# A change to a kernel

A Trainium2 kernel in raw Bass. Each change is traced through the code before it is run; then its result is given, and at the end why.

## The inputs

The reference program's inputs, by name, type and shape:

~~~text
x: float32 [16, 256, 512]
ctx_2048: float32 [16, 256, 512]
L0_attn_Wq: float32 [512, 512]
L0_attn_bq: float32 [512]
L0_attn_Wk: float32 [512, 512]
L0_attn_bk: float32 [512]
L0_attn_Wv: float32 [512, 512]
L0_attn_bv: float32 [512]
L0_attn_Wo: float32 [512, 512]
L0_attn_bo: float32 [512]
L0_attn_slopes: float32 [16]
L0_xattn_ssm_kernel: float32 [32, 512]
L0_xattn_D: float32 [32]
L0_ffn_router_gate: float32 [8, 512]
L0_ffn_expert_gate_up: float32 [8, 512, 512]
L0_ffn_expert_down: float32 [8, 256, 512]
~~~

## The kernel

This version passes the check below. Parts that the changes do not touch are left out, as marked.

~~~python
from contextlib import ExitStack
import concourse.bass as bass
from concourse import mybir
F32 = mybir.dt.float32
F32R = mybir.dt.float32r
BF16 = mybir.dt.bfloat16
I32 = mybir.dt.int32
U32 = mybir.dt.uint32
ALU = mybir.AluOpType
ACT = mybir.ActivationFunctionType
AX_X = mybir.AxisListType.X
P = 128
# ... lines 13 to 17 left out
def wait_apart(engine, semaphore, value, passed):
    engine.wait_ge(semaphore, value)
    engine.sem_inc(passed, 1)
# ... lines 21 to 33 left out
        last = pool.tensor_tensor(out, out, scratch, ALU.mult)
# ... lines 35 to 38 left out
def build_decoder(nc, x, ctx_t, wq_t, bq, wk_t, bk, wv_t, bv, wo_t, bo, slopes,
                  ssm_kernel, ssm_d, router_t, gate_up, down, out):
    B, T, E = x.shape
    H = slopes.shape[0]
    DH = E // H
    TT = T // P
    EC = E // P
    NT = B * TT
    HPC = P // DH
    Q_SCALE = DH ** -0.5
    SH = ssm_kernel.shape[0]
# ... lines 50 to 55 left out
    with ExitStack() as whole:
        def sem(name):
            return whole.enter_context(nc.semaphore(name))
        def sbuf(name, shape, dt=F32, scope=whole):
            return scope.enter_context(nc.sbuf_tensor(name, shape, dt))
        def psum(name, shape, scope):
            return scope.enter_context(nc.psum_tensor(name, shape, F32))
        passed = sem("passed")
# ... lines 64 to 84 left out
        kernel_pad = nc.dram_tensor("kernel_pad", [SH, P + E], F32)
# ... lines 86 to 93 left out
        with ExitStack() as scope:
            def sb(name, shape, dt=F32):
                return sbuf(name, shape, dt, scope)
            WEIGHT_BUFS = 2
            wq, wk, wv = [[sb(f"{name}_{part}", [P, EC, E], F32R) for part in ("hi", "lo")]
                          for name in ("wq", "wk", "wv")]
            xn_t = [sb(f"xn_t_{part}", [P, EC, T], F32R) for part in ("hi", "lo")]
            q_hi, q_lo, k_hi, k_lo = [sb(name, [P, EC, T], F32R) for name in ("q_hi", "q_lo", "k_hi", "k_lo")]
            x_in = [sb(f"x_in{i}", [P, TT, E]) for i in range(2)]
            xn = sb("xn", [P, TT, E])
            x1_stats_of = sb("x1_stats_of", [P, TT, 6])
            x1_moments_of = sb("x1_moments_of", [P, TT, 2])
            stats = sb("stats", [P, TT, 6])
            moments = sb("moments", [P, TT, 2])
            rstd = sb("rstd", [P, TT])
            x_mid = [sb(f"x_mid{i}", [P, TT, E]) for i in range(2)]
# ... lines 110 to 116 stand in the diff
            dist_neg = sb("dist_neg", [P, T + P])
            alibi = [sb(f"alibi{i}", [P, T + P]) for i in range(2)]
            kernel_row = sb("kernel_row", [SH, P + E])
            d_col = sb("d_col", [SH, 1])
            q_stack = sb("q_stack", [3 * DH, HPC, EC, T], F32R)
            k_stack = sb("k_stack", [3 * DH, HPC, EC, T], F32R)
            v = [sb(f"v{i}", [P, TT, E]) for i in range(2)]
# ... lines 124 to 136 left out
            o_norm = sb("o_norm", [P, HPC, T])
            o_t = [sb(f"o_t_{part}", [P, EC, T], F32R) for part in ("hi", "lo")]
# ... lines 139 to 148 left out
            small_load = sem("small_load")
            kernel_store = sem("kernel_store")
# ... lines 151 to 155 left out
            kernel_ready = sem("kernel_ready")
            stats_ready = sem("stats_ready")
            moments_ready = sem("moments_ready")
            rstd_ready = sem("rstd_ready")
            rstd_step = sem("rstd_step")
            xn_ready = sem("xn_ready")
            bias_added = sem("bias_added")
            xt_done = sem("xt_done")
            xt_kept = sem("xt_kept")
            q_done = sem("q_done")
            q_kept = sem("q_kept")
            k_done = sem("k_done")
            k_kept = sem("k_kept")
            v_done = sem("v_done")
            v_kept = sem("v_kept")
            inv_spread = sem("inv_spread")
            inv_kept = sem("inv_kept")
            inv_wide_ready = sem("inv_wide_ready")
            o_hi_kept = sem("o_hi_kept")
            o_lo_kept = sem("o_lo_kept")
            wo_done = sem("wo_done")
            x1_ready = sem("x1_ready")
            x1_stats = sem("x1_stats")
            x1_aggregated = sem("x1_aggregated")
            x1_moments = sem("x1_moments")
            x1_rstd_step = sem("x1_rstd_step")
            scores_ready = sem("scores_ready")
# ... lines 183 to 188 left out
            o_kept = sem("o_kept")
            def after(k, par):
                return (k, 1) if par == 0 else (k + 1, 0)
            def before(k, par):
                return (k, 0) if par == 1 else (k - 1, 1)
            def batch(k, par):
                return k * 2 + par
# ... lines 196 to 215 stand in the diff
                def load_x(k, par):
                    b = batch(k, par)
                    if not (isinstance(k, int) and k == 0):
                        sp.wait_ge(xn_ready, b * TT - TT)
                        sp.wait_ge(bias_added, b * TT - TT)
                    sp.dma_start(x_in[par][:], x_tiles[:, ds(b * TT, TT), :]).then_inc(x_load[par], 16)
                def store_x1(k, par):
                    b = batch(k, par)
                    sp.wait_ge(x1_ready, b * TT + TT)
                    sp.dma_start(x1_tiles[:, ds(b * TT, TT), :], x_mid[par][:]).then_inc(x1_stored[par], 16)
# ... lines 226 to 228 left out
                for src in (wq_t, wk_t, wv_t, wo_t):
                    for half in range(2):
                        if n >= WEIGHT_BUFS:
                            sp.wait_ge(w_ready, n + 1 - WEIGHT_BUFS)
                        if src is wo_t:
                            by_quad = src.rearrange("(c r d) f -> c d r f", c=EC, r=HPC)
                            for c in range(EC):
                                sp.dma_start(w_in[n % WEIGHT_BUFS][c * DH:c * DH + DH, :, :],
                                             by_quad[c][:, 2 * half:2 * half + 2, :]).then_inc(w_load[n % WEIGHT_BUFS], 16)
                        else:
                            sp.dma_start(w_in[n % WEIGHT_BUFS][:],
                                         src.rearrange("(h c p) f -> h p c f", h=2, p=P)[half])\
                                .then_inc(w_load[n % WEIGHT_BUFS], 16)
# ... lines 242 to 257 stand in the diff
                    sp.wait_ge(stack_load[r], B * STACK_LOADS)
                for par in range(2):
                    sp.wait_ge(x1_stored[par], GB // 2 * 16)
# ... lines 261 to 263 left out
                for par in range(2):
                    store_x1(B // 2 - 1, par)
                for par in range(2):
                    sp.wait_ge(x1_stored[par], B // 2 * 16)
                sp.wait_ge(kernel_store, 16)
            @block.gpsimd
            def _(pool):
# ... lines 271 to 275 left out
                pool.memset(kernel_row[:, 0:P], 0.0).then_inc(kernel_ready, 1)
# ... lines 277 to 279 left out
                def rstd_of(k, par):
                    wait_apart(pool, moments_ready, batch(k, par) * TT + TT, passed)
                    reciprocal_sqrt(pool, rstd[:], moments[:, :, 1], var_eps[:, 0:TT], newton[:, 0:TT], rstd_step,
# ... lines 283 to 313 stand in the diff
                    if not is_first(k, par):
                        wait_apart(pool, inv_spread, b * 2, passed)
                    for tt in range(TT):
# ... lines 317 to 332 stand in the diff
                reciprocal_sqrt(pool, all_rstd[:, 0:GT], all_moments[:, 0:GT, 1], var_eps[:, 0:GT], newton[:, 0:GT],
# ... lines 334 to 345 stand in the diff
                                last = pe.transpose(ps_proj[:, half, c * T + tt * P:c * T + tt * P + P],
# ... lines 347 to 356 stand in the diff
                    for e in range(EC):
                        for w_part, x_part in PARTS:
                            last = pe.matmul(ps_proj[:, half, c * T:c * T + T], w[w_part][:, e, f * P:f * P + P],
                                             xn_t[x_part][:, e, :], start=(e == 0 and w_part == x_part == 0),
                                             stop=(e == EC - 1 and w_part == 1))
                    if c == 1:
                        last.then_inc(done, 1)
                def token_rows(rows, w, tt, piece):
                    for e in (2 * piece, 2 * piece + 1):
                        for x_part, w_part in PARTS:
                            last = pe.matmul(ps_proj[:, tt, :], rows[x_part][:, e, tt * P:tt * P + P], w[w_part][:, e, :],
# ... lines 368 to 393 stand in the diff
                def scores(k, par, h):
                    b = batch(k, par)
                    r, c = h // EC, h % EC
                    if c == 0:
                        pe.wait_ge(stack_load[r], b * STACK_LOADS + STACK_LOADS)
                    if not is_first(k, par, h):
                        pe.wait_ge(max_ready, head(k, par, h) - 1)
# ... lines 401 to 403 left out
                    last.then_inc(scores_ready, 1)
                def probs_transposes(k, par, h):
                    pe.wait_ge(probs_ready, head(k, par, h) + 1)
# ... lines 407 to 413 left out
                def pv(k, par, r):
                    b = batch(k, par)
                    if r == 0:
                        pe.wait_ge(v_kept, b * TT + TT)
                    if r % 2 == 0 and not is_first(k, par):
                        pe.wait_ge(o_kept, b * 2 - 1 + r // 2)
                    for parity in range(2):
                        pe.wait_ge(probs_t_kept[parity], b * (H // 2) + (r + 1) * (HPC // 2))
                    for jt in range(TT):
                        for c in range(EC):
                            h = r * EC + c
                            features = slice(HEADS[h] * DH, HEADS[h] * DH + DH)
# ... lines 426 to 498 stand in the diff
                        f = 2 * half + c
                        dve.wait_ge(q_kept, n + (2 + c))
                        dve.scalar_tensor_tensor(q_lo[:, f, :], ps_proj[:, half, c * T:c * T + T], bq_col[:, f:f + 1],
                                                 q_hi[:, f, :], ALU.add, ALU.subtract).then_inc(q_kept, 1)
                def keep_k_lo(k, par, half):
                    n = batch(k, par) * (2 * EC) + half * 4
                    for c in range(2):
                        f = 2 * half + c
# ... lines 507 to 515 stand in the diff
                    dve.tensor_scalar(alibi[h % 2][:], dist_neg[:], slope_scaled[:, HEADS[h]:HEADS[h] + 1], None,
                                      ALU.mult).then_inc(alibi_ready, 1)
                def score_max(k, par, h):
                    g = head(k, par, h)
                    if not is_first(k, par, h):
                        dve.wait_ge(probs_ready, g - 1)
                    dve.wait_ge(alibi_ready, g + 1)
                    wait_apart(dve, scores_ready, g + 1, passed)
# ... lines 524 to 528 left out
                def keep_probs_t(k, par, h):
                    g = head(k, par, h)
                    dve.wait_ge(probs_t_ready, g + 1)
                    if not (is_first(k, par) and h < 2 * EC):
                        dve.wait_ge(pv_ready, quad(k, par, h // EC) - 1)
                    dve.tensor_copy(probs_t[h % (2 * HPC)][:], ps_probs_t[h % 2][:]).then_inc(probs_t_kept[h % 2], 1)
                def invert_sums(k, par):
                    b = batch(k, par)
                    dve.wait_ge(probs_ready, b * H + H)
                    dve.reciprocal(inv_sum[:], row_sum[par][:]).then_inc(inv_ready, 1)
                def normalise_o(k, par):
                    b = batch(k, par)
                    for half in range(2):
                        dve.wait_ge(pv_ready, b * HPC + 2 * half + 2)
                        dve.wait_ge(inv_kept, b * 2 + (half + 1))
# ... lines 544 to 576 stand in the diff
                            score_max(*nxt, 0)
                        if h + 2 < H:
# ... lines 579 to 611 stand in the diff
                def split_lo(n):
                    w, half = halves[n]
# ... lines 614 to 628 stand in the diff
                dve.wait_ge(alibi_step, 2)
                dve.tensor_tensor(dist_neg[:], dist_neg[:], dist[:], ALU.min).then_inc(alibi_step, 1)
                dve.tensor_scalar(slope_scaled[:], slope_row[:], 1 / Q_SCALE, None, ALU.mult).then_inc(alibi_step, 1)
                dve.tensor_tensor(kernel_row[:, P:P + 1], kernel_row[:, P:P + 1], d_col[:],
                                  ALU.add).then_inc(kernel_ready, 2)
                for half in range(2):
                    keep_q_lo(0, 0, half)
                split_lo(4)
# ... lines 637 to 644 stand in the diff
                head_alibi(0, 0, 0)
                head_alibi(0, 0, 1)
                score_max(0, 0, 0)
                dve.wait_ge(free_rows_store, 16)
                steps(dve, step)
                last = (B // 2 - 1, 1)
                if H - 1 in VECTOR_HEADS:
                    keep_probs_t(*last, H - 1)
                invert_sums(*last)
                normalise_o(*last)
# ... lines 655 to 670 stand in the diff
                        for r in range(HPC):
                            act.wait_ge(stack_load[r], batch(k, par) * STACK_LOADS)
                    if half:
                        act.wait_ge(q_kept, batch(k, par) * (2 * EC) + 4)
                    for c in range(2):
                        f = 2 * half + c
                        act.activation(q_hi[:, f, :], ps_proj[:, half, c * T:c * T + T], ACT.Identity,
                                       bias=bq_col[:, f:f + 1]).then_inc(q_kept, 1)
                def keep_k_hi(k, par, half):
                    act.wait_ge(k_done, batch(k, par) * 2 + (half + 1))
                    if half == 0 and not is_first(k, par):
                        for r in range(HPC):
                            act.wait_ge(stack_load[r], batch(k, par) * STACK_LOADS)
                    if half:
                        act.wait_ge(k_kept, batch(k, par) * (2 * EC) + 4)
                    for c in range(2):
                        f = 2 * half + c
                        act.activation(k_hi[:, f, :], ps_proj[:, half, c * T:c * T + T], ACT.Identity,
                                       bias=bk_col[:, f:f + 1]).then_inc(k_kept, 1)
                def exponentials(k, par, h):
# ... lines 691 to 694 left out
                    for tt in range(TT):
                        last = act.activation(probs[h % 2][:, tt, :], neg_scores[h % 2][:, tt, :], ACT.Exp,
                                              bias=neg_max[par][:, h, tt:tt + 1], scale=-1.0,
                                              accum_out=row_sum[par][:, tt, h:h + 1])
                    last.then_inc(probs_ready, 1)
                def keep_probs_t(k, par, h):
                    g = head(k, par, h)
                    act.wait_ge(probs_t_ready, g + 1)
                    if not (is_first(k, par) and h < 2 * EC):
                        act.wait_ge(pv_ready, quad(k, par, h // EC) - 1)
                    act.activation(probs_t[h % (2 * HPC)][:], ps_probs_t[h % 2][:], ACT.Copy).then_inc(probs_t_kept[h % 2], 1)
                def keep_inverses(k, par):
                    for half in range(2):
                        act.wait_ge(inv_spread, batch(k, par) * 2 + (half + 1))
# ... lines 709 to 719 stand in the diff
                            keep_probs_t(*prev, H - 1)
                        if h and h - 1 not in VECTOR_HEADS:
                            keep_probs_t(k, par, h - 1)
                        if h + 1 < H:
# ... lines 724 to 744 stand in the diff
                def split_hi(n):
                    w, half = halves[n]
                    act.wait_ge(w_load[n % WEIGHT_BUFS], n // WEIGHT_BUFS * 16 + (EC * 16 if w is wo else 16))
                    act.activation(w[0][:, 2 * half:2 * half + 2, :], w_in[n % WEIGHT_BUFS][:], ACT.Copy)\
# ... lines 749 to 764 stand in the diff
                act.wait_ge(w_ready, 8)
                act.wait_ge(free_rows_store, 16)
                act.wait_ge(alibi_step, 4)
                steps(act, step)
                if H - 1 not in VECTOR_HEADS:
                    keep_probs_t(B // 2 - 1, 1, H - 1)
                keep_inverses(B // 2 - 1, 1)
# ... lines 772 to 781 left out
            def sb(name, shape, dt=F32):
                return sbuf(name, shape, dt, scope)
# ... lines 784 to 861 left out
                def x_transposes(g, k, par):
                    n = k * 2 + (par + g * GB)
                    pe.wait_ge(c_xn, n * TT + TT)
                    pe.wait_ge(c_xt_kept, n + (1 - 2 + XT_START))
                    for c in range(EC):
                        for tt in range(TT):
                            last = pe.transpose(ps_y[par][:, c, tt * P:tt * P + P], xn_g[par][:, tt, c * P:c * P + P],
                                                ident[:])
                    last.then_inc(c_xt_done, 1)
# ... lines 871 to 920 left out
                def normalise(g, k, par):
                    n = k * 2 + (par + g * GB)
                    dve.wait_ge(c_xt_done, n + (1 - 2 + XT_DONE_START))
                    for tt in range(TT):
                        t = n * TT + tt
                        dve.tensor_scalar(xn_g[par][:, tt, :], row(x_res, t), all_moments[:, ds(t, 1), 0], all_rstd[:, ds(t, 1)],
                                          ALU.subtract, ALU.mult).then_inc(c_xn, 1)
# ... lines 928 to 987 left out
            def sb(name, shape, dt=F32):
                return sbuf(name, shape, dt, scope)
# ... lines 990 to 1539 left out
def kernel(x, ctx_2048, L0_attn_Wq, L0_attn_bq, L0_attn_Wk, L0_attn_bk, L0_attn_Wv, L0_attn_bv,
# ... lines 1541 to 1545 left out
    B, T, E = x.shape
# ... lines 1547 to 1570 left out
~~~

## The check

Each version is built for the chip and then run in the instruction-level simulator with its race detector on. The run must end, and the outputs must be finite and agree with the reference within bounds. A version can fail by a data race, a semaphore race, a deadlock, NaN or inf, wrong values, a read of memory that it has not written, or a refusal by the build. The simulator fills memory that was never written with NaN and refuses most reads of bytes that still belong to an earlier tile.

## Change 1, to the kernel above

~~~diff
--- before.py
+++ after.py
@@ -110,7 +110,7 @@
             wo = [sb(f"wo_{part}", [P, EC, E], F32R) for part in ("hi", "lo")]
             bq_col = sb("bq_col", [P, EC])
             bk_col = sb("bk_col", [P, EC])
-            bv_row = sb("bv_row", [P, E])
+            bv_col = sb("bv_col", [P, HPC])
             bo_row = sb("bo_row", [P, E])
             slope_row = sb("slope_row", [P, H])
             slope_scaled = sb("slope_scaled", [P, H])
@@ -196,20 +196,27 @@
             def head(k, par, h):
                 return k * (2 * H) + (par * H + h)
             HEADS = [c * HPC + r for r in range(HPC) for c in range(EC)]
-            INV_SLOT, NORM_SLOT = 1, 2
-            O_SLOTS, Q_SLOTS, K_SLOTS, V_SLOTS = (4, 5, 5, 6), (7, 8, 8, 9), (9, 10, 10, 11), (12, 13, 14, 15)
-            VECTOR_HEADS = (1, 5, 9, 13)
+            SPREAD_SLOT, NORM_SLOT, O_LO_SLOT = 1, 2, 4
+            Q_SLOTS, K_SLOTS, O_SLOTS, V_SLOTS = (3, 4, 5, 6), (7, 8, 9, 10), (11, 11, 12, 12), (13, 14, 14, 15)
+            X1_SLOTS = (13, 14)
+            BIAS_SLOT, STATS_SLOTS, RSTD_SLOT, XN_SLOTS = 1, (6, 7), 7, (11, 12)
+            VECTOR_HEADS = (2, 6, 15)
             STACK_LOADS = 6 * 16
+            SMALL_LOADS = 10
+            def after_next(k, par):
+                return k + 1, par
             def quad(k, par, r):
                 return batch(k, par) * HPC + r
             def is_first(k, par, h=0):
                 return isinstance(k, int) and k == 0 and par == 0 and h < 2
             def steps(eng, emit):
-                emit(0, 0, False, True)
-                with eng.Fori(0, B // 2 - 1) as k:
-                    emit(k, 1, True, True)
-                    emit(k + 1, 0, True, True)
-                emit(B // 2 - 1, 1, True, False)
+                emit(0, 0, False, True, True)
+                with eng.Fori(0, B // 2 - 2) as k:
+                    emit(k, 1, True, True, True)
+                    emit(k + 1, 0, True, True, True)
+                emit(B // 2 - 2, 1, True, True, True)
+                emit(B // 2 - 1, 0, True, True, False)
+                emit(B // 2 - 1, 1, True, False, False)
             block = scope.enter_context(nc.Block())
             @block.sync
             def _(sp):
@@ -242,16 +249,30 @@
                         n += 1
                 sp.wait_ge(free_row_step, 2)
                 sp.dma_start(row_table.rearrange("(p k) c -> p k c", p=P), free_rows[:]).then_inc(free_rows_store, 16)
-                load_x(1, 0)
-                load_x(1, 1)
-                sp.wait_ge(kernel_ready, 3)
-                sp.dma_start(kernel_pad[:, :], kernel_row[:]).then_inc(kernel_store, 16)
-                with sp.Fori(2, B // 2) as k:
-                    for par in range(2):
-                        store_x1(k - 2, par)
-                        load_x(k, par)
-                for par in range(2):
-                    store_x1(B // 2 - 2, par)
+                def stack(k, par, r, q_part):
+                    sp.wait_ge(q_kept if q_part else k_kept, batch(k, par) * (2 * EC) + 2 * EC)
+                    if not is_first(k, par):
+                        sp.wait_ge(scores_ready, head(k, par, r * EC) + EC - H)
+                    to, parts = (q_stack, (q_hi, q_lo, q_hi)) if q_part else (k_stack, (k_hi, k_hi, k_lo))
+                    for n, part in enumerate(parts):
+                        sp.dma_start(to[n * DH:n * DH + DH, r, :, :].bitcast(F32),
+                                     part[r * DH:r * DH + DH, :, :].bitcast(F32))\
+                            .then_inc(stack_load[r], 16)
+                STACK_ORDER = ((0, True), (1, True), (0, False), (1, False), (2, True), (2, False), (3, True), (3, False))
+                def step(k, par, has_before, has_after, has_after_next):
+                    if has_after_next:
+                        load_x(*after_next(k, par))
+                    if not has_before:
+                        sp.wait_ge(kernel_ready, 3)
+                        sp.dma_start(kernel_pad[:, :], kernel_row[:]).then_inc(kernel_store, 16)
+                    if has_after:
+                        for r, q_part in STACK_ORDER:
+                            stack(*after(k, par), r, q_part)
+                    if has_before and has_after:
+                        store_x1(*before(k, par))
+                for r, q_part in STACK_ORDER:
+                    stack(0, 0, r, q_part)
+                steps(sp, step)
                 sp.wait_ge(v_done, B * TT)
                 sp.wait_ge(bias_added, B * TT)
                 for r in range(HPC):
@@ -283,31 +304,16 @@
                                     batch(k, par) * RSTD_OPS, rstd_ready, passed)
                 def add_output_bias(k, par):
                     b = batch(k, par)
-                    pool.wait_ge(small_load, 16 * 7)
-                    wait_apart(pool, xn_ready, b * TT + TT, passed)
+                    pool.wait_ge(small_load, 16 * SMALL_LOADS)
+                    wait_apart(pool, x_load[par], k * 16 + 16, passed)
                     if not (isinstance(k, int) and k == 0):
                         wait_apart(pool, x1_stored[par], k * 16, passed)
                         wait_apart(pool, x1_stats, b * TT - TT, passed)
                     for tt in range(TT):
                         pool.tensor_tensor(x_mid[par][:, tt, :], x_in[par][:, tt, :], bo_row[:], ALU.add)\
                             .then_inc(bias_added, 1)
-                def stack(k, par, r, q_part):
-                    b = batch(k, par)
-                    wait_apart(pool, q_kept if q_part else k_kept, b * (2 * EC) + 2 * EC, passed)
-                    if not is_first(k, par):
-                        wait_apart(pool, scores_ready, head(k, par, r * EC) + EC - H, passed)
-                    to, parts = (q_stack, (q_hi, q_lo, q_hi)) if q_part else (k_stack, (k_hi, k_hi, k_lo))
-                    for n, part in enumerate(parts):
-                        pool.dma_start(to[n * DH:n * DH + DH, r, :, :], part[r * DH:r * DH + DH, :, :])\
-                            .then_inc(stack_load[r], 16)
-                STACK_ORDER = [(0, True), (1, True), (2, True), (0, False), (1, False), (2, False), (3, True), (3, False)]
-                STACK_SLOTS = (8, 9, 10, 11, 12, 13, 14, 15)
                 rstd_of(0, 0)
                 rstd_of(0, 1)
-                add_output_bias(0, 0)
-                for r in range(HPC):
-                    for q_part in (True, False):
-                        stack(0, 0, r, q_part)
                 def widen_inverses(k, par):
                     b = batch(k, par)
                     wait_apart(pool, inv_ready, b + 1, passed)
@@ -317,16 +323,14 @@
                         last = pool.tensor_copy(inv_wide[:, tt, :].rearrange("p (h d) -> p h d", d=DH),
                                                 inv_sum[:, tt, :].unsqueeze(2).to_broadcast([P, H, DH]))
                     last.then_inc(inv_wide_ready, 1)
-                def step(k, par, has_before, has_after):
+                def step(k, par, has_before, has_after, has_after_next):
                     for i in range(H):
                         if has_before and i == 0:
                             widen_inverses(*before(k, par))
-                        if has_before and has_after and i == 1:
-                            rstd_of(*after(k, par))
-                        if has_after and i == 7:
-                            add_output_bias(*after(k, par))
-                        if has_after and i in STACK_SLOTS:
-                            stack(*after(k, par), *STACK_ORDER[STACK_SLOTS.index(i)])
+                        if i == BIAS_SLOT:
+                            add_output_bias(k, par)
+                        if has_after_next and i == RSTD_SLOT:
+                            rstd_of(*after_next(k, par))
                 steps(pool, step)
                 widen_inverses(B // 2 - 1, 1)
                 pool.wait_ge(x1_moments, GB)
@@ -334,12 +338,12 @@
                                 x1_rstd_step, 0, x1_rstd, passed)
             @block.tensor
             def _(pe):
-                def x_transposes(k, par, bank_read, read):
+                def x_transposes(k, par):
                     b = batch(k, par)
                     pe.wait_ge(xn_ready, b * TT + TT)
                     for half in range(2):
-                        if bank_read is not None:
-                            pe.wait_ge(bank_read, read + half)
+                        if not is_first(k, par):
+                            pe.wait_ge(v_kept, b * TT - TT + half + 1)
                         for c in range(2):
                             for tt in range(TT):
                                 e = 2 * half + c
@@ -347,10 +351,12 @@
                                                     xn[:, tt, e * P:e * P + P], ident[:])
                         last.then_inc(xt_done, 1)
                 PARTS = ((0, 0), (0, 1), (1, 0))
-                def q_or_k(k, par, half, c, w, done):
+                def q_or_k(k, par, half, c, w, done, inverses_read):
                     b = batch(k, par)
                     if c == 0 and w is wq:
                         pe.wait_ge(xt_kept, b * 4 + 4)
+                        if inverses_read:
+                            pe.wait_ge(inv_kept, b * 2 - 4 + half + 1)
                     elif c == 0:
                         pe.wait_ge(q_kept, b * (2 * EC) + (4 * half + 4))
                     f = 2 * half + c
@@ -368,26 +374,32 @@
                                              start=(e == 0 and w_part == x_part == 0),
                                              stop=(e == EC - 1 and x_part == 1))
                     return last
-                def v_rows(k, par, tt, piece):
+                def v_rows(k, par, tt, piece, rows_added):
                     if piece == 0:
                         pe.wait_ge(k_kept, batch(k, par) * (2 * EC) + (4 * tt + 4))
+                        if rows_added:
+                            pe.wait_ge(x1_ready, batch(k, par) * TT - 2 * TT + tt + 1)
                     last = token_rows(xn_t, wv, tt, piece)
                     if piece == 1:
                         last.then_inc(v_done, 1)
-                def spread_inverses(k, par, v_read):
+                def spread_inverses(k, par, has_after_next):
                     pe.wait_ge(inv_wide_ready, batch(k, par) + 1)
                     for half in range(2):
-                        if v_read is not None:
-                            pe.wait_ge(v_kept, v_read + half)
+                        if has_after_next:
+                            pe.wait_ge(xt_kept, batch(k, par) * 4 + (2 * 4 + 2 * half + 2))
+                        else:
+                            pe.wait_ge(x1_ready, batch(k, par) * TT - TT + half + 1)
                         for c in range(2):
                             r = 2 * half + c
                             for tt in range(TT):
                                 last = pe.transpose(ps_proj[:, half, c * T + tt * P:c * T + tt * P + P],
                                                     inv_wide[:, tt, r * P:r * P + P], ident[:])
                         last.then_inc(inv_spread, 1)
-                def output_rows(k, par, tt, piece):
+                def output_rows(k, par, tt, piece, keys_after):
                     if piece == 0:
-                        pe.wait_ge(o_lo_kept, batch(k, par) * 2 + 2)
+                        pe.wait_ge(o_lo_kept, batch(k, par) * 2 * EC // 2 + EC)
+                        if keys_after:
+                            pe.wait_ge(k_kept, batch(k, par) * (2 * EC) + 4 * EC + (4 * tt + 4))
                     last = token_rows(o_t, wo, tt, piece)
                     if piece == 1:
                         last.then_inc(wo_done, 1)
@@ -426,73 +438,68 @@
                             last = pe.matmul(ps_o[c * DH:c * DH + DH, r, :], v[par][:, jt, features],
                                              probs_t[h % (2 * HPC)][:, jt, :], start=(jt == 0), stop=(jt == TT - 1))
                     last.then_inc(pv_ready, 1)
-                def step(k, par, has_before, has_after):
+                def step(k, par, has_before, has_after, has_after_next):
                     b, prev, nxt = batch(k, par), before(k, par), after(k, par)
                     for h in range(H):
                         if h + 2 < H:
                             scores(k, par, h + 2)
                         elif has_after:
                             scores(*nxt, h + 2 - H)
-                        if has_before and h == INV_SLOT:
-                            spread_inverses(*prev, b * TT + 1)
-                        for n, slot in enumerate(O_SLOTS):
-                            if has_before and h == slot:
-                                output_rows(*prev, n // 2, n % 2)
-                        if has_after and h == O_SLOTS[-1]:
-                            if has_before:
-                                x_transposes(*nxt, x1_ready, b * TT - TT + 1)
-                            else:
-                                x_transposes(*nxt, v_kept, 1)
-                        if has_after:
-                            for n in range(4):
-                                if h == Q_SLOTS[n]:
-                                    q_or_k(*nxt, n // 2, n % 2, wq, q_done)
-                                if h == K_SLOTS[n]:
-                                    q_or_k(*nxt, n // 2, n % 2, wk, k_done)
-                                if h == V_SLOTS[n]:
-                                    v_rows(*nxt, n // 2, n % 2)
+                        if has_after and h == 0:
+                            x_transposes(*nxt)
+                        if has_before and h == SPREAD_SLOT:
+                            spread_inverses(*prev, has_after)
+                        for n in range(4):
+                            if has_after and h == Q_SLOTS[n]:
+                                q_or_k(*nxt, n // 2, n % 2, wq, q_done, has_before)
+                            if has_after and h == K_SLOTS[n]:
+                                q_or_k(*nxt, n // 2, n % 2, wk, k_done, False)
+                            if has_before and h == O_SLOTS[n]:
+                                output_rows(*prev, n // 2, n % 2, has_after)
+                            if has_after and h == V_SLOTS[n]:
+                                v_rows(*nxt, n // 2, n % 2, has_before)
                         probs_transposes(k, par, h)
                         if h and h % EC == 0:
                             pv(k, par, h // EC - 1)
                         elif h == 0 and has_before:
                             pv(*prev, HPC - 1)
                 pe.wait_ge(consts, 2)
-                x_transposes(0, 0, None, 0)
+                x_transposes(0, 0)
                 for w, done, halves in ((wq, q_done, 2), (wk, k_done, 4)):
                     pe.wait_ge(w_ready, halves)
                     for n in range(4):
-                        q_or_k(0, 0, n // 2, n % 2, w, done)
+                        q_or_k(0, 0, n // 2, n % 2, w, done, False)
                 pe.wait_ge(w_ready, 6)
                 for n in range(4):
-                    v_rows(0, 0, n // 2, n % 2)
+                    v_rows(0, 0, n // 2, n % 2, False)
                 pe.wait_ge(w_ready, 8)
                 scores(0, 0, 0)
                 scores(0, 0, 1)
                 steps(pe, step)
                 pv(B // 2 - 1, 1, HPC - 1)
-                spread_inverses(B // 2 - 1, 1, None)
+                spread_inverses(B // 2 - 1, 1, False)
                 for n in range(4):
-                    output_rows(B // 2 - 1, 1, n // 2, n % 2)
+                    output_rows(B // 2 - 1, 1, n // 2, n % 2, False)
             @block.vector
             def _(dve):
-                def token_stats(k, par):
+                def token_stats(k, par, tt):
                     dve.wait_ge(x_load[par], k * 16 + 16)
-                    for tt in range(TT):
-                        dve.bn_stats(stats[:, tt, :], x_in[par][:, tt, :]).then_inc(stats_ready, 1)
-                def token_moments(k, par):
+                    dve.bn_stats(stats[:, tt, :], x_in[par][:, tt, :]).then_inc(stats_ready, 1)
+                    if tt == 0:
+                        return
                     wait_apart(dve, stats_ready, batch(k, par) * TT + TT, passed)
-                    for tt in range(TT):
-                        dve.bn_aggr(moments[:, tt, :], stats[:, tt, :]).then_inc(moments_ready, 1)
+                    for t in range(TT):
+                        dve.bn_aggr(moments[:, t, :], stats[:, t, :]).then_inc(moments_ready, 1)
                 def normalise(k, par, tt):
                     dve.wait_ge(rstd_ready, batch(k, par) + 1)
                     dve.tensor_scalar(xn[:, tt, :], x_in[par][:, tt, :], moments[:, tt, 0:1], rstd[:, tt:tt + 1],
                                       ALU.subtract, ALU.mult).then_inc(xn_ready, 1)
-                def keep_t_lo(k, par, to, kept):
+                def keep_t_lo(k, par):
                     for half in range(2):
-                        dve.wait_ge(kept, batch(k, par) * 4 + (2 * half + 1))
-                        dve.tensor_tensor(to[1][:, 2 * half:2 * half + 2, :],
+                        dve.wait_ge(xt_kept, batch(k, par) * 4 + (2 * half + 1))
+                        dve.tensor_tensor(xn_t[1][:, 2 * half:2 * half + 2, :],
                                           ps_proj[:, half, :].rearrange("p (c t) -> p c t", t=T),
-                                          to[0][:, 2 * half:2 * half + 2, :], ALU.subtract).then_inc(kept, 1)
+                                          xn_t[0][:, 2 * half:2 * half + 2, :], ALU.subtract).then_inc(xt_kept, 1)
                 def keep_q_lo(k, par, half):
                     n = batch(k, par) * (2 * EC) + half * 4
                     for c in range(2):
@@ -507,9 +514,6 @@
                         dve.wait_ge(k_kept, n + (2 + c))
                         dve.scalar_tensor_tensor(k_lo[:, f, :], ps_proj[:, half, c * T:c * T + T], bk_col[:, f:f + 1],
                                                  k_hi[:, f, :], ALU.add, ALU.subtract).then_inc(k_kept, 1)
-                def keep_v(k, par, tt):
-                    dve.wait_ge(v_done, batch(k, par) * TT + (tt + 1))
-                    dve.tensor_tensor(v[par][:, tt, :], ps_proj[:, tt, :], bv_row[:], ALU.add).then_inc(v_kept, 1)
                 def head_alibi(k, par, h):
                     if not is_first(k, par, h):
                         dve.wait_ge(max_ready, head(k, par, h) - 1)
@@ -544,33 +548,30 @@
                         dve.tensor_tensor(o_norm[:, 2 * half:2 * half + 2, :], ps_o[:, 2 * half:2 * half + 2, :],
                                           inv_b[:, 2 * half:2 * half + 2, :], ALU.mult).then_inc(o_kept, 1)
                 def keep_o_lo(k, par):
-                    for half in range(2):
-                        dve.wait_ge(o_hi_kept, batch(k, par) * 2 + (half + 1))
-                        dve.tensor_tensor(o_t[1][:, 2 * half:2 * half + 2, :], o_norm[:, 2 * half:2 * half + 2, :],
-                                          o_t[0][:, 2 * half:2 * half + 2, :], ALU.subtract).then_inc(o_lo_kept, 1)
+                    for r in range(HPC):
+                        dve.wait_ge(o_hi_kept, batch(k, par) * HPC + (r + 1))
+                        dve.scalar_tensor_tensor(o_t[1][:, r, :], o_norm[:, r, :], bv_col[:, r:r + 1], o_t[0][:, r, :],
+                                                 ALU.add, ALU.subtract).then_inc(o_lo_kept, 1)
                 def add_attention(k, par, tt):
                     b = batch(k, par)
                     dve.wait_ge(wo_done, b * TT + (tt + 1))
                     dve.wait_ge(bias_added, b * TT + TT)
                     dve.tensor_tensor(x_mid[par][:, tt, :], ps_proj[:, tt, :], x_mid[par][:, tt, :],
                                       ALU.add).then_inc(x1_ready, 1)
-                def x1_statistics(k, par):
+                def x1_statistics(k, par, tt):
                     b = batch(k, par)
-                    dve.wait_ge(x1_ready, b * TT + TT)
-                    for tt in range(TT):
-                        dve.bn_stats(x1_stats_of[:, tt, :], x_mid[par][:, tt, :]).then_inc(x1_stats, 1)
+                    dve.wait_ge(x1_ready, b * TT + (tt + 1))
+                    dve.bn_stats(x1_stats_of[:, tt, :], x_mid[par][:, tt, :]).then_inc(x1_stats, 1)
+                    if tt == 0:
+                        return
                     wait_apart(dve, x1_stats, b * TT + TT, passed)
-                    for tt in range(TT):
-                        dve.bn_aggr(x1_moments_of[:, tt, :], x1_stats_of[:, tt, :]).then_inc(x1_aggregated, 1)
+                    for t in range(TT):
+                        dve.bn_aggr(x1_moments_of[:, t, :], x1_stats_of[:, t, :]).then_inc(x1_aggregated, 1)
                     dve.wait_ge(x1_aggregated, b * TT + TT)
                     dve.tensor_copy(all_moments[:, ds(b * TT, TT), :], x1_moments_of[:]).then_inc(x1_moments, 1)
-                def step(k, par, has_before, has_after):
+                def step(k, par, has_before, has_after, has_after_next):
                     prev, nxt = before(k, par), after(k, par)
                     for h in range(H):
-                        if h == 0 and has_before and H - 1 in VECTOR_HEADS:
-                            keep_probs_t(*prev, H - 1)
-                        if h and h - 1 in VECTOR_HEADS:
-                            keep_probs_t(k, par, h - 1)
                         if h + 1 < H:
                             score_max(k, par, h + 1)
                         elif has_after:
@@ -579,33 +580,33 @@
                             head_alibi(k, par, h + 2)
                         elif has_after:
                             head_alibi(*nxt, h + 2 - H)
+                        if h == 0 and has_before and H - 1 in VECTOR_HEADS:
+                            keep_probs_t(*prev, H - 1)
+                        if h and h - 1 in VECTOR_HEADS:
+                            keep_probs_t(k, par, h - 1)
                         if has_before and h == 0:
                             invert_sums(*prev)
                         if has_before and h == NORM_SLOT:
                             normalise_o(*prev)
-                        if has_before and h == NORM_SLOT + 1:
+                        if has_before and h == O_LO_SLOT:
                             keep_o_lo(*prev)
-                        if has_before and h in (O_SLOTS[1], O_SLOTS[3]):
-                            add_attention(*prev, O_SLOTS.index(h) // 2)
-                        if has_before and h == O_SLOTS[3] + 1:
-                            x1_statistics(*prev)
-                        if has_after:
-                            if h == 0 and has_before:
-                                token_stats(*nxt)
-                                token_moments(*nxt)
-                            if h in (2, 3):
-                                normalise(*nxt, h - 2)
-                            if h == O_SLOTS[-1]:
-                                keep_t_lo(*nxt, xn_t, xt_kept)
-                            for half in range(2):
-                                if h == Q_SLOTS[2 * half + 1]:
-                                    keep_q_lo(*nxt, half)
-                                if h == K_SLOTS[2 * half + 1]:
-                                    keep_k_lo(*nxt, half)
-                                if h == V_SLOTS[2 * half + 1]:
-                                    keep_v(*nxt, half)
-                token_stats(0, 0)
-                token_moments(0, 0)
+                        if has_after and h == 1:
+                            keep_t_lo(*nxt)
+                        for half in range(2):
+                            if has_before and h == X1_SLOTS[half]:
+                                add_attention(*prev, half)
+                            if has_after and h == Q_SLOTS[2 * half + 1] + 1:
+                                keep_q_lo(*nxt, half)
+                            if has_after and h == K_SLOTS[2 * half + 1] + 1:
+                                keep_k_lo(*nxt, half)
+                            if has_before and h == X1_SLOTS[half]:
+                                x1_statistics(*prev, half)
+                            if has_after_next and h == STATS_SLOTS[half]:
+                                token_stats(*after_next(k, par), half)
+                            if has_after_next and h == XN_SLOTS[half]:
+                                normalise(*after_next(k, par), half)
+                for tt in range(TT):
+                    token_stats(0, 0, tt)
                 for tt in range(TT):
                     normalise(0, 0, tt)
                 halves = [(w, half) for w in (wq, wk, wv, wo) for half in range(2)]
@@ -614,15 +615,17 @@
                     dve.wait_ge(w_hi_ready, n + 1)
                     dve.tensor_tensor(w[1][:, 2 * half:2 * half + 2, :], w_in[n % WEIGHT_BUFS][:],
                                       w[0][:, 2 * half:2 * half + 2, :], ALU.subtract).then_inc(w_ready, 1)
-                token_stats(0, 1)
-                token_moments(0, 1)
+                for tt in range(TT):
+                    token_stats(0, 1, tt)
                 split_lo(0)
                 split_lo(1)
-                keep_t_lo(0, 0, xn_t, xt_kept)
+                keep_t_lo(0, 0)
+                for tt in range(TT):
+                    normalise(0, 1, tt)
                 split_lo(2)
                 split_lo(3)
                 dve.wait_ge(consts, 3)
-                dve.wait_ge(small_load, 16 * 7)
+                dve.wait_ge(small_load, 16 * SMALL_LOADS)
                 dve.tensor_copy(dist[:], dist_i[:]).then_inc(alibi_step, 1)
                 dve.wait_ge(alibi_step, 1)
                 dve.tensor_scalar(dist_neg[:], dist[:], -1.0, None, ALU.mult).then_inc(alibi_step, 1)
@@ -637,8 +640,6 @@
                 split_lo(5)
                 for half in range(2):
                     keep_k_lo(0, 0, half)
-                for tt in range(TT):
-                    keep_v(0, 0, tt)
                 split_lo(6)
                 split_lo(7)
                 dve.wait_ge(alibi_step, 4)
@@ -655,16 +656,19 @@
                 keep_o_lo(*last)
                 for tt in range(TT):
                     add_attention(*last, tt)
-                x1_statistics(*last)
+                    x1_statistics(*last, tt)
             @block.scalar
             def _(act):
-                def keep_t_hi(k, par, to, done, kept):
+                def keep_t_hi(k, par):
                     for half in range(2):
-                        act.wait_ge(done, batch(k, par) * 2 + (half + 1))
+                        act.wait_ge(xt_done, batch(k, par) * 2 + (half + 1))
                         if half:
-                            act.wait_ge(kept, batch(k, par) * 4 + 2)
-                        act.activation(to[0][:, 2 * half:2 * half + 2, :], ps_proj[:, half, :], ACT.Copy)\
-                            .then_inc(kept, 1)
+                            act.wait_ge(xt_kept, batch(k, par) * 4 + 2)
+                        act.activation(xn_t[0][:, 2 * half:2 * half + 2, :], ps_proj[:, half, :], ACT.Copy)\
+                            .then_inc(xt_kept, 1)
+                def keep_v(k, par, tt):
+                    act.wait_ge(v_done, batch(k, par) * TT + (tt + 1))
+                    act.activation(v[par][:, tt, :], ps_proj[:, tt, :], ACT.Copy).then_inc(v_kept, 1)
                 def keep_q_hi(k, par, half):
                     act.wait_ge(q_done, batch(k, par) * 2 + (half + 1))
                     if half == 0 and not is_first(k, par):
@@ -709,11 +713,11 @@
                         act.activation(inv_b[:, 2 * half:2 * half + 2, :], ps_proj[:, half, :], ACT.Copy)\
                             .then_inc(inv_kept, 1)
                 def keep_o_hi(k, par):
-                    for half in range(2):
-                        act.wait_ge(o_kept, batch(k, par) * 2 + (half + 1))
-                        act.activation(o_t[0][:, 2 * half:2 * half + 2, :], o_norm[:, 2 * half:2 * half + 2, :], ACT.Copy)\
+                    for r in range(HPC):
+                        act.wait_ge(o_kept, batch(k, par) * 2 + (r // 2 + 1))
+                        act.activation(o_t[0][:, r, :], o_norm[:, r, :], ACT.Identity, bias=bv_col[:, r:r + 1])\
                             .then_inc(o_hi_kept, 1)
-                def step(k, par, has_before, has_after):
+                def step(k, par, has_before, has_after, has_after_next):
                     prev, nxt = before(k, par), after(k, par)
                     for h in range(H):
                         if h == 0 and has_before and H - 1 not in VECTOR_HEADS:
@@ -724,21 +728,26 @@
                             exponentials(k, par, h + 1)
                         elif has_after:
                             exponentials(*nxt, 0)
-                        if has_before and h == INV_SLOT:
+                        if has_before and h == SPREAD_SLOT:
                             keep_inverses(*prev)
                         if has_before and h == NORM_SLOT:
                             keep_o_hi(*prev)
-                        if has_after and h == O_SLOTS[-1]:
-                            keep_t_hi(*nxt, xn_t, xt_done, xt_kept)
+                        if has_after and h == 0:
+                            keep_t_hi(*nxt)
                         for half in range(2):
+                            if has_after and h == V_SLOTS[2 * half + 1]:
+                                keep_v(*nxt, half)
                             if has_after and h == Q_SLOTS[2 * half + 1]:
                                 keep_q_hi(*nxt, half)
                             if has_after and h == K_SLOTS[2 * half + 1]:
                                 keep_k_hi(*nxt, half)
                 for dst, src in ((bq_col, bq), (bk_col, bk)):
                     act.dma_start(dst[:], src).then_inc(small_load, 16)
-                for dst, src in ((bv_row, bv), (bo_row, bo), (slope_row, slopes)):
+                for dst, src in ((bo_row, bo), (slope_row, slopes)):
                     act.dma_start(dst[:], src.partition_broadcast(P)).then_inc(small_load, 16)
+                by_quad = bv.rearrange("(c r d) -> c d r", c=EC, r=HPC)
+                for c in range(EC):
+                    act.dma_start(bv_col[c * DH:c * DH + DH, :], by_quad[c]).then_inc(small_load, 16)
                 act.dma_start(d_col[:], ssm_d.rearrange("(h o) -> h o", o=1)).then_inc(small_load, 16)
                 act.dma_start(kernel_row[:, P:], ssm_kernel).then_inc(small_load, 16)
                 halves = [(w, half) for w in (wq, wk, wv, wo) for half in range(2)]
@@ -749,16 +758,18 @@
                         .then_inc(w_hi_ready, 1)
                 split_hi(0)
                 split_hi(1)
-                keep_t_hi(0, 0, xn_t, xt_done, xt_kept)
+                keep_t_hi(0, 0)
                 split_hi(2)
                 split_hi(3)
-                act.wait_ge(small_load, 16 * 7)
+                act.wait_ge(small_load, 16 * SMALL_LOADS)
                 for half in range(2):
                     keep_q_hi(0, 0, half)
                 split_hi(4)
                 split_hi(5)
                 for half in range(2):
                     keep_k_hi(0, 0, half)
+                for tt in range(TT):
+                    keep_v(0, 0, tt)
                 split_hi(6)
                 split_hi(7)
                 exponentials(0, 0, 0)
~~~

### Trace

1. The diff in order.
   - `bv_row` becomes `bv_col [P, HPC]`.
   - Slot tables, `SMALL_LOADS`, `after_next` and `steps` change; three steps are peeled at the end.
   - SP takes over the `stack` DMAs, `load_x` and `store_x1` inside `step`.
   - Pool loses the stacks; `add_output_bias` waits on `x_load`; `rstd_of` runs two batches ahead.
   - PE: `x_transposes` moves to slot 0, `spread_inverses` stays at slot 1, O moves to 11-12, V to 13-15. All share the two banks `ps_proj[:, 0/1, :]` with new waits.
   - DVE: statistics are split by `tt`, `keep_v` leaves, and `keep_o_lo` adds `bv_col`.
   - ACT: gains `keep_v`, a biased `keep_o_hi` per r, and four `bv_col` DMAs.
   Sizes below take H=16, EC=HPC=4, TT=2 and b = batch number; B=16 serves as the example.

2. `steps`. Emitted batches: 0, then pairs (2k+1, 2k+2) for k = 0..5, giving 1..12, then 13, 14, 15. Each appears once. `has_after_next` is true through 13, so `after_next` reaches 15. Complete.

3. `small_load`. bq and bk give 2, bo and slopes 2, bv 4, d_col 1, kernel_row 1: ten, equal to `SMALL_LOADS`. `bv_col[c*DH+d, r]` receives bv[(c*4+r)*32+d], and `ps_o[c*DH.., r]` holds head `c*HPC + r`. The indices match. Moving bv past the normalised probabilities is sound, since each row sums to 1. ACT waits for 160 before its first use of it; DVE does too.

4. SP stacks. Each (r, part) adds 48, both parts 96 = `STACK_LOADS`. Does the next batch refill early? `scores_ready >= head + EC - H` is 16b+4r-12, so quad r of batch b-1 has been consumed. Overwriting `q_hi` waits for `stack_load[r] >= b*96` on all r. The DMA endpoints are both F32 after the bitcast, so no cast arises on the SP queue. Closed.

5. `load_x` for batch b+2 in step b waits for `xn_ready` and `bias_added` at (b+1)*2: batches 0..b. Pool's bias for b is at slot 1 of step b, needing the store of b-2, which SP issued at the end of step b-1. No cycle. Stores cover 0..14-1 inside the steps; the last two follow them.

6. `xn` is single. DVE writes batch b+2 at slots 11 and 12; PE read batch b+1 in slot 0. DVE's `keep_t_lo` waits for `xt_kept` 4(b+1)+3, which ACT raises only after `xt_done` of half 1. Ordered. The prologue has `keep_t_lo(0, 0)` before `normalise(0, 1)` too.

7. `rstd` and `moments`: the new aggregation waits for `stats_ready`, raised by `bn_stats` issued after DVE's previous normalise, and pool waits for `moments_ready`. In x1 statistics, tt=1 waits for both `x1_stats` values before `bn_aggr`. Closed.

8. `VECTOR_HEADS` is now (2, 6, 15). DVE runs `score_max(h+1)` before `keep_probs_t(h-1)`; its scores were issued at PE slot h-1, and `pv(r)` comes at slot 4r+4, so no cycle forms there. ACT at slot 0 waits for `xt_kept` 4n+2 from DVE slot 1, which needs scores issued at PE slot 0, earlier exponentials and, through `xt_kept` 4n+1, ACT's own first half behind `xt_done`. Progress holds.

9. `ps_proj` in a middle step b.
   - `x_transposes(b+1)` waits for `v_kept` 2b+half+1: v of batch b has been read.
   - Spread of b-1 waits for `xt_kept` 4(b-1)+8+2half+2 = 4(b+1)+2half+2: read.
   - Q waits for `inv_kept` 2(b-1)+half+1; K waits for `q_kept`.
   - Output rows wait for `k_kept` 8(b+1)+4tt+4.
   - V waits for `x1_ready` 2(b-1)+tt+1.
   Each bank is handed on properly.

10. `ps_proj` in the last step, b=15, `has_after` false. `x_transposes` is not issued, so its `v_kept` wait is absent. `spread_inverses(14, False)` takes the else branch: `x1_ready >= 14*2 - 2 + half + 1`, i.e. 27 and 28, batch 13's reads. But the last writer of these banks is `v_rows(15)`, issued in step 14 slots 13-15 after those very values. Their reader is ACT's `keep_v(15, half)`, at slots `V_SLOTS[1]`=14 and `V_SLOTS[3]`=15. The removed code waited for `v_kept` here. Does another path order it?

11. For half 0: ACT runs `keep_v(.., 0)` in slot 14, before `exponentials(15, 0)` in slot 15. PE's `probs_transposes` of (15, 0) waits for `probs_ready` 241, and the Trainium skill's PSUM page says ScalarE's queue is strict FIFO. Half 0 is covered.

12. For half 1: ACT slot 15 runs `keep_probs_t` of head 14, then `exponentials(*nxt, 0)`, then `keep_v(.., 1)`. PE before the spread:
   - `scores(15, 2)` and `scores(15, 3)` wait for `max_ready` up to 242, i.e. maxima of heads 0 and 1. Those need `probs_ready` 240 at most.
   - `probs_transposes` needs 241, incremented before `keep_v(.., 1)`.
   - `pv(14, 3)` needs the probability copies of batch 14, also before it (head 15 is DVE's); its r=3 skips the `v_kept` wait.
   - `inv_wide_ready` 15 comes from pool after `inv_ready` 15, and DVE's `invert_sums(14)` waits only for `probs_ready` 240.
   Nothing on PE, DVE or pool at that point waits for an ACT instruction after `keep_v(15, 1)`. The next `v_kept` wait is `pv(15, 0)` at slot 4. So PE's transpose write to bank 1 and ACT's read of bank 1 are unordered. The omitted lines concern score, softmax and transpose buffers and show no such wait.

13. Remaining spot: after the loop, `spread_inverses(15, False)` waits for `x1_ready` 29 and 30, batch 14's reads, truly the last ones. `o_lo_kept` counts four per batch, and 4b+4 matches. `v[par]` is overwritten only after `v_done`, behind the older pv on PE. These close.

14. Forecast. The one open place is bank 1 of `ps_proj` in the final step: a wait aimed at batch 13's attention reads where batch 15's v is still being copied out. The PSUM page treats two engines on one bank as an error, and a detector following semaphores should report the pair even if ACT usually finishes earlier. The counts and cycles examined elsewhere give no earlier failure.

Verdict before the run: it fails with a data race (chance of passing: 14 in 100).

### Result

The version was refused by the build.

~~~text
ValueError: Your last dimension for in_bv ap.ap=[[1, 32], [32, 4]] isn't contiguous! This results in O(n) DMAs for 1 element each. Fix or silence with `dma_start(..., allow_slow_non_contiguous=True)` or `with nc.allow_non_contiguous_dma(reason=...)`, which add [1, 1] padding
  line 1579, in kernel: build_decoder(nc, *args)
  line 660, in build_decoder: @block.scalar
  line 750, in _: act.dma_start(bv_col[c * DH:c * DH + DH, :], by_quad[c]).then_inc(small_load, 16)
~~~

## Trying a fix

The build refuses `act.dma_start(bv_col[c * DH:c * DH + DH, :], by_quad[c])`. The rearrange "(c r d) -> c d r", which the change added, gives `in_bv` the pattern [[1, 32], [32, 4]]: 32 features at step 1, then 4 quads at step 32, so the last dimension is not contiguous. One load per head, written like `d_col` with a trailing dimension of one, supplies the same layout. That makes 4 * 4 loads beside six others, so `SMALL_LOADS` must be 22. The other printed small loads have no such strided last dimension. Steps 10 to 12 found a second, separate fault that the refusal hid: `spread_inverses` in the last step does not wait for `keep_v` of batch 15. Its else branch must also wait for `v_kept` 31 and 32, capped at `B * TT` for the call after the loop.

~~~diff
--- before.py
+++ after.py
@@ -203,5 +203,5 @@
             VECTOR_HEADS = (2, 6, 15)
             STACK_LOADS = 6 * 16
-            SMALL_LOADS = 10
+            SMALL_LOADS = 6 + EC * HPC
             def after_next(k, par):
                 return k + 1, par
@@ -389,4 +389,5 @@
                             pe.wait_ge(xt_kept, batch(k, par) * 4 + (2 * 4 + 2 * half + 2))
                         else:
+                            pe.wait_ge(v_kept, min(batch(k, par) * TT + TT + half + 1, B * TT))
                             pe.wait_ge(x1_ready, batch(k, par) * TT - TT + half + 1)
                         for c in range(2):
@@ -746,7 +747,8 @@
                 for dst, src in ((bo_row, bo), (slope_row, slopes)):
                     act.dma_start(dst[:], src.partition_broadcast(P)).then_inc(small_load, 16)
-                by_quad = bv.rearrange("(c r d) -> c d r", c=EC, r=HPC)
+                by_head = bv.rearrange("(n d o) -> n d o", d=DH, o=1)
                 for c in range(EC):
-                    act.dma_start(bv_col[c * DH:c * DH + DH, :], by_quad[c]).then_inc(small_load, 16)
+                    for r in range(HPC):
+                        act.dma_start(bv_col[c * DH:c * DH + DH, r:r + 1], by_head[c * HPC + r]).then_inc(small_load, 16)
                 act.dma_start(d_col[:], ssm_d.rearrange("(h o) -> h o", o=1)).then_inc(small_load, 16)
                 act.dma_start(kernel_row[:, P:], ssm_kernel).then_inc(small_load, 16)
~~~

Each load now reads 32 adjacent values into one column, and all three waits on `small_load` follow `SMALL_LOADS` to 352. The `v_kept` wait orders bank 1 in the last step and adds no cycle: `keep_v` of batch 15 needs only `v_done`, raised in step 14. The cap keeps the final call reachable. The risk left is in what the refusal hid: the bitcast stack DMAs, the reordered queues and the left-out waits have not yet run. Chance of passing: 62 in 100.

The patched version passed the check.

The run confirms both edits together; not on a chip. No run tested the `v_kept` wait alone, so the race stays unproven. The load edit only quiets the refusal: 512 elements still land one per partition and column, now through sixteen DMAs in place of four. The kept `x1_ready` wait is redundant in the last step. "`keep_v` of batch 15 needs only `v_done`" is false: for half 1 ACT first runs `exponentials(15, 0)`. No cycle follows.

## Why change 1 failed

The rule that decides the case comes from the message: in raw Bass, as here, `dma_start` refuses a last dimension that is not contiguous unless this is explicitly allowed. The Trainium skill's DMA page gives the cost behind it, one descriptor per element. Before the change, `bv_row` was loaded with `partition_broadcast(P)` and kept the elements of a row together.

The patch meets the rule because each load reads 32 adjacent values. The cost remains, because `bv_col` wants one value per partition in each column.

The second fault found by the trace rests on another rule. A write to a bank and quadrant that another engine shares must be ordered after that engine's last access to it, here the copy of batch 15's v, by its own wait or through other waits and queue order; a wait for an earlier reader alone is not enough. The removed code passed `b * TT + 1` as `v_read`, which in the last step gave exactly the `v_kept` values 31 and 32.

On a chip. The build refuses this version, so no program exists and nothing reaches a chip.

The trace in hindsight. Step 3 went wrong. It visited this very load and worked out that `bv_col[c*DH+d, r]` receives bv[(c*4+r)*32+d], then tested only whether the indices match. That expression already shows a stride of 1 in `d` and 32 in `r`, with `r` last. The DMA's legality was assumed. The forecast in step 14 and the verdict, a data race, were therefore wrong about how this version fails, since a refusal by the build precedes any race report.

Steps 10 to 12 recount correctly. `spread_inverses(14, False)` waits for `x1_ready` 27 and 28, the values that `v_rows(15)` waits for, and neither shows that `keep_v(15, 1)` has finished. Step 12 also says that the omitted lines show no such wait, which the printed code cannot confirm. This second fault is likely real, but no run showed it: the failing version never ran, and the patched version already waits for `v_kept`.

To carry over. When a change regroups a DRAM vector for a new `dma_start`, write out the [step, count] pairs of the source and check that the last one with a count above 1 steps by 1, or that the slow form is allowed on purpose, besides checking that the right elements land.
